# A change to a kernel

A Trainium2 kernel in Tile for eight cores. Each change is traced through the code before it is run; then its result is given, and at the end why.

## The inputs

From the reference program:

~~~python
kernel_name = 'mk_hybrid_d1_jaxref_r4_a27b57'
~~~

The reference program's inputs, by name, type and shape, before any split over the cores:

~~~text
L0_attn_a_x: bfloat16 [8, 512, 256]
L0_attn_a_Wq: bfloat16 [256, 256]
L0_attn_a_Wkv: bfloat16 [256, 256]
L0_attn_a_Wo: bfloat16 [256, 256]
L0_attn_a_bo: bfloat16 [256]
L0_attn_a_Wo0: bfloat16 [256, 256]
L0_attn_a_bo0: bfloat16 [256]
L0_attn_b_Wr: bfloat16 [256, 256]
L0_attn_b_Wk: bfloat16 [256, 256]
L0_attn_b_Wv: bfloat16 [256, 256]
L0_attn_b_Wg: bfloat16 [256, 256]
L0_attn_b_Wt: bfloat16 [256, 256]
L0_attn_b_Wa: bfloat16 [256, 256]
L0_attn_b_Wb: bfloat16 [256, 256]
L0_attn_b_Wo: bfloat16 [256, 256]
L0_attn_b_conv_w: bfloat16 [256, 1, 4]
L0_attn_b_base_decay: bfloat16 [256]
L0_attn_b_ln_weight: bfloat16 [256]
L0_ffn_w_up: bfloat16 [1024, 256]
L0_ffn_w_down: bfloat16 [256, 1024]
~~~

## The kernel

This version passes the check below. Parts that the changes do not touch are left out, as marked.

~~~python
import numpy as np
import ml_dtypes
import concourse.bass as bass
from concourse import mybir
from concourse.kernels.custom_comms.mesh import tile_mesh_allgather_device
A = mybir.AluOpType
F = mybir.ActivationFunctionType
X = mybir.AxisListType.X
f32 = mybir.dt.float32
# ... lines 10 to 16 stand in the diff
    a = ap.unsqueeze(axis)
    shape = list(a.shape)
    shape[axis] = n
    return a.to_broadcast(shape)
def _consts():
    p = np.arange(128)
    same = (p[:, None] // 16 == p[None, :] // 16).astype(np.float32)
    ident = np.eye(128, dtype=np.float32)
    ext = np.zeros((128, 16, 128), np.float32)
    for i in range(16):
        ext[:, i, :] = same * (p[None, :] % 16 == i)
# ... lines 28 to 41 left out
    first = b16(np.concatenate([ident, irep, masks.reshape(128, -1)], 1))
    late = b16(np.concatenate([-same, same / 16, ident * ehi, ident * (eps - ehi), np.ones((128, 128)), ext.reshape(128, -1)], 1))
    rot = np.concatenate([np.cos(fr), np.sin(fr), hm], 1).astype(np.float32)
    return first, late, rot
def kernel(tc, ins, outs):
    nc = tc.nc
    W = {k.replace("L0_", ""): v[:] for k, v in ins.items()}
    out = outs[0]
    first_np, late_np, rot_np = _consts()
    first_d = nc.inline_tensor(first_np, name="c_first")
# ... lines 52 to 57 stand in the diff
        early = ExitStack()
        ep = early.enter_context(tc.sbuf_pool(name="ep", bufs=1))
        xr = ep.tile([128, 4, 256], bf, name="xr")
        nc.sync.dma_start(out=xr[:], in_=W["attn_a_x"][0].rearrange("(a p) d -> p a d", p=128))
        wq = ep.tile([128, 2, 2, 256], bf, name="wq")
        nc.sync.dma_start(out=wq[:, 1], in_=W["attn_a_Wkv"].rearrange("(a p) d -> p a d", p=128))
        nc.sync.dma_start(out=wq[:, 0], in_=W["attn_a_Wq"].rearrange("(a p) d -> p a d", p=128))
        cf = cp.tile([128, first_np.shape[1]], bf, name="cf")
        nc.sync.dma_start(out=cf[:], in_=first_d[:, :])
        rot = ep.tile([128, rot_np.shape[1]], f32, name="rot")
        nc.sync.dma_start(out=rot[:], in_=rot_d[:, :])
        cl = cp.tile([128, late_np.shape[1]], bf, name="cl")
        tu = ep.tile([128, 2, 1024], bf, name="tu")
        td = ep.tile([128, 8, 256], bf, name="td")
        wbT = cp.tile([128, 8, 2, 256], bf, name="wbT")
# ... lines 73 to 75 left out
        for j, nm in enumerate(("Wb", "Wa", "Wv", "Wk", "Wt", "Wr", "Wg", "Wo")):
            nc.sync.dma_start_transpose(out=wbT[:, j], in_=W["attn_b_" + nm])
        wo = ep.tile([128, 2, 2, 256], bf, name="wo")
        for j, nm in enumerate(("attn_a_Wo0", "attn_a_Wo")):
# ... lines 80 to 89 left out
        lnw = cp.tile([128, 256], bf, name="lnw")
        nc.gpsimd.dma_start(out=lnw[:], in_=W["attn_b_ln_weight"].unsqueeze(0).to_broadcast([128, 256]))
        ident = cf[:, 0:128]
        irep = cf[0:64, 128:256]
        masks = cf[0:64, 256:1280].rearrange("p (m k) -> p m k", m=2)
        nblk, blk16, eI, eI2, ones = (cl[:, k * 128:(k + 1) * 128] for k in range(5))
        ext = cl[:, 640:640 + 2048].rearrange("p (i m) -> p i m", i=16)
# ... lines 97 to 101 left out
        def transposes(ps_pool, dst, srcs, eng):
# ... lines 103 to 106 left out
            src = pt[:, 0:n * 128]
            if len(dst.shape) == 3:
                src = src.rearrange("p (a b) -> p a b", a=dst.shape[1])
            if eng == "v":
                nc.vector.tensor_copy(out=dst, in_=src)
            else:
                nc.scalar.copy(out=dst, in_=src)
        def stats(xin):
            mv = sm.tile([128, 4, 2], f32, name="mv")
            st = sm.tile([128, 4, 6], f32, name="st")
            for t in range(4):
                nc.vector.bn_stats(out=st[:, t], in_=xin[:, t])
                nc.vector.bn_aggr(out=mv[:, t], in_=st[:, t])
            return mv
        def normalize(pool, xin, mv, r, nm):
            xn = pool.tile([128, 4, 256], bf, name=nm)
            for t in range(4):
                nc.vector.tensor_scalar(out=xn[:, t], in0=xin[:, t], scalar1=mv[:, t, 0:1], scalar2=r[:, t:t + 1], op0=A.subtract, op1=A.mult)
            return xn
        def to_T(pool, ps_pool, xn, nm):
            xT = pool.tile([128, 2, 512], bf, name=nm)
            for a in range(2):
                transposes(ps_pool, xT[:, a], [xn[:, t, a * 128:(a + 1) * 128] for t in range(4)], "v" if a else "s")
# ... lines 130 to 136 stand in the diff
            ap = es.enter_context(tc.sbuf_pool(name="ap", bufs=1))
            aw = es.enter_context(tc.sbuf_pool(name="aw", bufs=3))
            ps = es.enter_context(tc.psum_pool(name="ps", bufs=2))
            pss = es.enter_context(tc.psum_pool(name="pss", bufs=4))
            pso = es.enter_context(tc.psum_pool(name="pso", bufs=2))
            mv = stats(xr)
            r = sm.tile([128, 4], f32, name="lnr")
            nc.scalar.activation(out=r[:], in_=mv[:, :, 1], func=F.Sqrt, bias=EPS5)
            nc.vector.reciprocal(out=r[:], in_=r[:])
            xn = normalize(ap, xr, mv, r, "xna")
            xT = to_T(ap, ps, xn, "xTa")
# ... lines 148 to 150 left out
            nc.vector.tensor_scalar(out=rv[:, :, 0], in0=wv[:, :, 1], scalar1=-1.0, scalar2=None, op0=A.mult)
            nc.vector.tensor_copy(out=rv[:, :, 1], in_=wv[:, :, 0])
            qk = []
            for m in (1, 0):
                dst = ap.tile([128, 2, 512], bf, name=f"qk{m}")
                for g in range(2):
                    tt = []
                    for wsrc, tab in ((wq, cos), (wrot, sin)):
                        p_ = pss.tile([128, 512], f32, name="s_ps")
                        for a in range(2):
                            nc.tensor.matmul(p_[:], wsrc[:, m, a, g * 128:(g + 1) * 128], xT[:, a], start=(a == 0), stop=(a == 1))
                        t_ = aw.tile([128, 512], f32, name="rt")
# ... lines 163 to 168 left out
            for g in range(2):
                for h in range(8):
                    src = qT[:, g].rearrange("p (s q) -> p s q", s=8)
# ... lines 172 to 177 left out
            for nm, src, dst_ in (("u", tu, wuT), ("d", td, wdT)):
                fl, dst = src[:].rearrange("p a b -> p (a b)"), dst_[:].rearrange("p a b -> p (a b)")
                ac = ap.tile([128, 1], f32, name="ac" + nm)
                nc.scalar.activation(out=dst, in_=fl, func=F.Abs, accum_out=ac[:])
                p_ = pss.tile([128, 512], f32, name="s_ps")
# ... lines 183 to 220 left out
                    P = aw.tile([128, 4, 128], bf, name="P")
# ... lines 222 to 243 left out
        def ffn(xin, xout, tag):
            with ExitStack() as es:
                fp = es.enter_context(tc.sbuf_pool(name="fp" + tag, bufs=1))
                fw = es.enter_context(tc.sbuf_pool(name="fw" + tag, bufs=3))
                ps = es.enter_context(tc.psum_pool(name="fps" + tag, bufs=2))
                pso = es.enter_context(tc.psum_pool(name="fpo" + tag, bufs=1))
                mv = stats(xin)
                l = sm.tile([128, 4], f32, name="lnl")
                nc.scalar.activation(out=l[:], in_=mv[:, :, 1], func=F.Sqrt)
                vr = sm.tile([128, 4], f32, name="vr")
                nc.scalar.activation(out=vr[:], in_=mv[:, :, 1], func=F.Sqrt, bias=EPS5)
                r = sm.tile([128, 4], f32, name="ffr")
                nc.vector.scalar_tensor_tensor(out=r[:], in0=vr[:], scalar=1e-8, in1=l[:], op0=A.mult, op1=A.add)
                nc.vector.reciprocal(out=r[:], in_=r[:])
                xn = normalize(fp, xin, mv, r, "xnf")
                xT = to_T(fp, ps, xn, "xTf")
                hT = fp.tile([128, 8, 512], bf, name="hT")
                ssq = pso.tile([128, 4], f32, name="ssq")
                for f in range(8):
                    p_ = ps.tile([128, 512], f32, name="pp")
                    for a in range(2):
                        nc.tensor.matmul(p_[:], wuT[:, a, f * 128:(f + 1) * 128], xT[:, a], start=(a == 0), stop=(a == 1))
                    nc.scalar.activation(out=hT[:, f], in_=p_[:], func=F.Gelu)
                    h2 = fw.tile([128, 512], bf, name="h2")
                    nc.vector.tensor_tensor(out=h2[:], in0=hT[:, f], in1=hT[:, f], op=A.mult)
                    for t in range(4):
                        nc.tensor.matmul(ssq[:, t:t + 1], h2[:, t * 128:(t + 1) * 128], ones[:, 0:1], start=(f == 0 and t == 0), stop=(f == 7 and t == 3), skip_group_check=True)
                sc = sm.tile([128, 4], f32, name="fsc")
                nc.scalar.activation(out=sc[:], in_=ssq[:], func=F.Sqrt, scale=1.0 / 1024)
                nc.vector.tensor_scalar(out=sc[:], in0=sc[:], scalar1=1e-8, scalar2=None, op0=A.add)
                nc.vector.reciprocal(out=sc[:], in_=sc[:])
                for t in range(4):
                    p_ = ps.tile([128, 512], f32, name="pp")
                    for f in range(8):
                        nc.tensor.matmul(p_[:, 0:256], hT[:, f, t * 128:(t + 1) * 128], wdT[:, f], start=(f == 0), stop=(f == 7))
                    nc.vector.scalar_tensor_tensor(out=xout[:, t], in0=p_[:, 0:256], scalar=sc[:, t:t + 1], in1=xin[:, t], op0=A.mult, op1=A.add)
        ffn(x1, x2, "1")
        early.close()
        L, WU, S = 58, 48, 8
        T = L + WU
        CHUNKS = (0, 10, 22, 34, 46, 58)
        NFILL = 1
        C = 2 * S
        with ExitStack() as es:
            bp = es.enter_context(tc.sbuf_pool(name="bp", bufs=1))
            KK = bp.tile([128, L, 9, 2], bf, name="KK")
# ... lines 290 to 306 stand in the diff
                r = sm.tile([128, 4], f32, name="bR")
                nc.scalar.activation(out=r[:], in_=mv[:, :, 1], func=F.Sqrt, bias=EPS5)
                nc.vector.reciprocal(out=r[:], in_=r[:])
                xn = normalize(pp, x2, mv, r, "xnb")
                xT = pp.tile([128, 2, 515], bf, name="xTb")
                nc.vector.memset(xT[:, :, 0:3], 0.0)
                for a in range(2):
                    transposes(ps, xT[:, a, 3:515], [xn[:, t, a * 128:(a + 1) * 128] for t in range(4)], "v" if a else "s")
                def proj(j, g):
                    p_ = ps.tile([128, 512], f32, name="pp")
                    for a in range(2):
                        nc.tensor.matmul(p_[:], wbT[:, j, a, g * 128:(g + 1) * 128], xT[:, a, 3:515], start=(a == 0), stop=(a == 1))
                    return p_
                def perm(ap_, dst, g):
                    nt = 8 * L
                    yield ap_[:, 0:nt].rearrange("p (s l) -> p l s", l=L), dst[:, :, 0:8, g], lambda o: o[:, 0:nt].rearrange("p (s l) -> p l s", l=L)
                    yield ap_[:, nt:512], dst[:, 0:512 - nt, 8, g], lambda o: o[:, nt:512]
                ebd = pp.tile([128, 2], f32, name="ebd")
                nc.scalar.activation(out=ebd[:], in_=bd[:], func=F.Exp, scale=-1.0)
                for g in range(2):
                    p_ = proj(4, g)
# ... lines 328 to 334 left out
                    p_ = proj(3, g)
                    for src, dst, _ in perm(p_[:], kL, g):
                        nc.scalar.copy(out=dst, in_=src)
                    p_ = proj(2, g)
# ... lines 339 to 342 left out
                for lo, hi in zip(CHUNKS, CHUNKS[1:]):
                    for k, t_ in enumerate((KV, WR)):
                        for h in range(8):
                            src = bcast(kd[k, h * 16:(h + 1) * 16, lo:hi].rearrange("i l c -> i (l c)"), 16, 0)
                            (nc.sync if h % 2 else nc.sync).dma_start(out=t_[h * 16:(h + 1) * 16, :, lo:hi].rearrange("p i l c -> p i (l c)"), in_=src)
                for g in range(2):
                    p_ = proj(0, g)
# ... lines 350 to 354 left out
                    for src, dst, v_ in perm(p2[:], BB, g):
                        nc.vector.tensor_tensor(out=dst, in0=src, in1=v_(kf[:]), op=A.mult)
                    for j, dst in ((5, rT), (6, gT)):
                        p_ = proj(j, g)
                        th = pw.tile([128, 512], f32, name="th")
                        nc.scalar.activation(out=th[:], in_=p_[:], func=F.Tanh, scale=0.5)
                        nc.gpsimd.tensor_scalar(out=dst[:, g], in0=th[:], scalar1=0.5, scalar2=0.5, op0=A.mult, op1=A.add)
                dg = pp.tile([128, 2, 4, 128], bf, name="dg")
                cs = pp.tile([128, 2, 4], f32, name="cs")
                nc.vector.tensor_scalar(out=cs[:], in0=cw[:], scalar1=0.1, scalar2=None, op0=A.mult)
                for a in range(2):
                    for k in range(4):
                        nc.gpsimd.tensor_scalar(out=dg[:, a, k], in0=ident, scalar1=cs[:, a, k:k + 1], scalar2=None, op0=A.mult)
                for t in range(4):
                    p_ = ps.tile([128, 512], f32, name="pp")
                    for a in range(2):
                        for k in range(4):
                            nc.tensor.matmul(p_[:, a * 128:(a + 1) * 128], xT[:, a, t * 128 + k:t * 128 + k + 128], dg[:, a, k], start=(k == 0), stop=(k == 3))
# ... lines 373 to 621 stand in the diff
            (nc.sync, nc.scalar)[b % 2].dma_start(out=out[b].rearrange("(a p) d -> p a d", p=128), in_=every[:, b].rearrange("p (a d) -> p a d", a=4))
~~~

## The check

Each version is built for the chip and then run in the instruction-level simulator with its race detector on. The run must end, and the outputs must be finite and agree with the reference within bounds. A version can fail by a data race, a semaphore race, a deadlock, NaN or inf, wrong values, a read of memory that it has not written, or a refusal by the build. The simulator fills memory that was never written with NaN and refuses most reads of bytes that still belong to an earlier tile. Tile gives a tile its slot at its first write; tiles of one tag take their slots in the order in which the code first writes them, while other ready work may be reordered; a deadlock over slots is found when the kernel is built.

## Change 1, to the kernel above

~~~diff
--- before.py
+++ after.py
@@ -10,7 +10,8 @@
 bf = mybir.dt.bfloat16
 u16 = mybir.dt.uint16
 NEG = -1.0e30
-HTOL2, HMAX = 0.25e10, 573.0
+HTOL, HMAX = 0.5e5, 573.0
+GROUPS = (0, 16, 30, 42, 50, 54)
 def input_shard_spec():
     return {"L0_attn_a_x": (("core_a", "core_b", "hbm"), None, None)}
 def bcast(ap, n, axis):
@@ -52,6 +53,7 @@
     late_d = nc.inline_tensor(late_np, name="c_late")
     rot_d = nc.inline_tensor(rot_np, name="c_rot")
     from contextlib import ExitStack
+    from types import SimpleNamespace
     with ExitStack() as top:
         cp = top.enter_context(tc.sbuf_pool(name="cp", bufs=1))
         sm = top.enter_context(tc.sbuf_pool(name="sm", bufs=2))
@@ -130,7 +132,8 @@
             return xT
         x1 = ep.tile([128, 4, 256], f32, name="x1")
         x2 = cp.tile([128, 4, 256], f32, name="x2")
-        x3 = cp.tile([128, 4, 256], f32, name="x3")
+        x3 = x2
+        mine = cp.tile([128, 4, 256], bf, name="mine")
         wuT = cp.tile([128, 2, 1024], bf, name="wuT")
         wdT = cp.tile([128, 8, 256], bf, name="wdT")
         with ExitStack() as es:
@@ -290,17 +293,17 @@
             BB = bp.tile([128, L, 9, 2], bf, name="BB")
             rT = bp.tile([128, 2, 512], bf, name="rT")
             gT = bp.tile([128, 2, 512], bf, name="gT")
-            kL = bp.tile([128, L, 9, 2], bf, name="kL")
             vL = bp.tile([128, L, 9, 2], bf, name="vL")
-            wL = bp.tile([128, L, 9, 2], bf, name="wL")
             KV = bp.tile([128, 16, L, 18], bf, name="KV")
             WR = bp.tile([128, 16, L, 18], bf, name="WR")
             xg = bp.tile([128, 4, 256], f32, name="xg")
             kd = nc.dram_tensor("kd", [2, 128, L, 18], bf)
-            for t_ in (kL, vL, wL):
-                nc.gpsimd.memset(t_[:, WU:L, 8, :], 0.0)
             with ExitStack() as e2:
                 pp = e2.enter_context(tc.sbuf_pool(name="pp", bufs=1))
+                kL = pp.tile([128, L, 9, 2], bf, name="kL")
+                wL = pp.tile([128, L, 9, 2], bf, name="wL")
+                for t_ in (kL, vL, wL):
+                    nc.gpsimd.memset(t_[:, WU:L, 8, :], 0.0)
                 pw = e2.enter_context(tc.sbuf_pool(name="pw", bufs=2))
                 ps = e2.enter_context(tc.psum_pool(name="bps", bufs=2))
                 mv = stats(x2)
@@ -373,249 +376,275 @@
                     nc.vector.tensor_tensor(out=xg[:, t], in0=p_[:, 0:256], in1=xn[:, t], op=A.add)
                     nc.gpsimd.tensor_tensor(out=xg[:, t], in0=xg[:, t], in1=x2[:, t], op=A.add)
             oT = bp.tile([128, 2, 512], bf, name="oTb")
+            keep = bp.tile([128, 6, 16, C], bf, name="keep")
+            env = SimpleNamespace()
+            E_ = mybir.EngineType
+            ENGINES = {E_.PE, E_.DVE, E_.Activation, E_.Pool}
+            def scan_pools(es_, tag, first):
+                env.hp = es_.enter_context(tc.sbuf_pool(name="hp" + tag, bufs=1))
+                env.hr = es_.enter_context(tc.sbuf_pool(name="hr" + tag, bufs=2))
+                env.sw = es_.enter_context(tc.sbuf_pool(name="sw" + tag, bufs=3))
+                env.sx = es_.enter_context(tc.sbuf_pool(name="sx" + tag, bufs=2))
+                pp_ = es_.enter_context(tc.psum_pool(name="sp" + tag, bufs=1))
+                if first:
+                    env.H0 = env.hp.tile([128, 2, WU, 16, 8], bf, name="H0")
+                env.warm = pp_.tile([128, 512], f32, name="warm")
+                env.Pt = [pp_.tile([128, 16, 8], f32, name=f"P{x}") for x in range(2)]
+                env.Ut = [pp_.tile([128, 16, 8], f32, name=f"U{x}") for x in range(2)]
+                env.Qt = [pp_.tile([128, 2, 16, 8], f32, name=f"Q{x}") for x in range(2)]
+                env.xt = pp_.tile([128, 2, 256], f32, name="xt")
+            def kv_unit(ch, i, n=1):
+                lo, hi = CHUNKS[ch:ch + 2]
+                v = KV[:, i:i + n, lo:hi].rearrange("p i l c -> p i (l c)")
+                nc.vector.tensor_tensor(out=v, in0=v, in1=bcast(vL[:, lo:hi].rearrange("p l s g -> p (l s g)"), n, 1), op=A.mult)
+            def col(tile_, x, tau):
+                q, l = divmod(tau, L)
+                return tile_[:, :, l, 2 * q + 8 * x:2 * q + 8 * x + 8]
+            def colb(tile_, x, tau):
+                q, l = divmod(tau, L)
+                return bcast(tile_[:, l].rearrange("p s g -> p (s g)")[:, 2 * q + 8 * x:2 * q + 8 * x + 8], 16, 1)
+            def extract(Hu, Hd, n, parts):
+                for k, H in enumerate((Hu, Hd)):
+                    for i in range(16):
+                        yield "pe"
+                        rhs = H(i)
+                        o_ = env.xt[:, k, 0:n]
+                        if len(rhs.shape) == 4:
+                            o_ = o_.rearrange("p (a l c) -> p a l c", a=2, c=8)
+                        else:
+                            o_ = o_.rearrange("p (l c) -> p l c", c=2)
+                        nc.tensor.matmul(o_, ext[:, i], rhs, start=(i == 0), stop=(i == 15), skip_group_check=True)
+                rd = env.hp.tile([128, 256], f32, name="rd")
+                for k in range(0, n, 28):
+                    yield "dve"
+                    nc.vector.reciprocal(out=rd[:, k:min(n, k + 28)], in_=env.xt[:, 1, k:min(n, k + 28)])
+                yield "dve"
+                of = env.hp.tile([128, 256], f32, name="of")
+                nc.vector.scalar_tensor_tensor(out=of[:, 0:n], in0=env.xt[:, 0, 0:n], scalar=16e-5, in1=rd[:, 0:n], op0=A.mult, op1=A.mult)
+                for src, dst, rr in parts(of[:, 0:n]):
+                    yield "dve"
+                    nc.vector.tensor_tensor(out=dst, in0=src, in1=rr, op=A.mult)
+            def parts0(of):
+                for g in range(2):
+                    yield of.rearrange("p (l g) -> p g l", g=2)[:, g], oT[:, g, 0:WU], rT[:, g, 0:WU]
+            def parts1(k, n):
+                def f(of):
+                    for g in range(2):
+                        v = lambda t_: t_[:, g, WU:512].rearrange("p (a s l) -> p a s l", a=2, l=L)[:, :, :, k:k + n]
+                        o = of.rearrange("p (a l s g) -> p g a s l", a=2, s=4, g=2)[:, g]
+                        yield o, v(oT), v(rT)
+                return f
+            class Side:
+                def __init__(self):
+                    self.q, self.kind = [], None
+                def add(self, gen):
+                    self.q.append(gen)
+                    if len(self.q) == 1:
+                        self.kind = next(gen)
+                def go(self, kind, n=1):
+                    k = 0
+                    while self.q and k < n and (kind is None or self.kind == kind):
+                        try:
+                            self.kind = next(self.q[0])
+                        except StopIteration:
+                            self.q.pop(0)
+                            self.kind = next(self.q[0]) if self.q else None
+                        k += 1
+                    return k
+            class Stream:
+                def __init__(self, x, u, ed):
+                    self.x, self.u, self.ed = x, u, ed
+                    self.dprev = None
+                def t(self, nm, dt=bf):
+                    pool = env.sw if nm in ("u", "ed", "sr", "z", "ws") else env.sx
+                    return pool.tile([128, 16, 8], dt, name=f"{nm}{self.x}")[:]
+            def run(t0, t1, ust, edst, first):
+                side, hist = Side(), {}
+                todo = [(ch, i) for ch in range(1, 5) for i in range(16)] if first else []
+                st = [Stream(x, ust[x], edst[x]) for x in range(2)]
+                def ring(k, x, tau):
+                    g = max(k_ for k_ in range(len(GROUPS)) if GROUPS[k_] <= tau - WU)
+                    if g not in hist:
+                        n = (GROUPS + (L,))[g + 1] - GROUPS[g]
+                        pool, z_, n = (env.hr, "", 16) if n > 8 else (env.hp, str(g), n)
+                        hist[g] = [pool.tile([128, 2, n, 16, 8], bf, name=nm + z_) for nm in ("HU", "HD")]
+                    return hist[g][k][:, x, tau - WU - GROUPS[g]]
+                def place(k, s_, tau, nm):
+                    if tau >= WU:
+                        return ring(k, s_.x, tau)
+                    if first and s_.x == 0:
+                        return env.H0[:, k, tau]
+                    return s_.t(nm)
+                def rescale(tau):
+                    return tau % 4 == 3 and tau - 1 > t0
+                def kv_at(s_, tau):
+                    return s_.kv if rescale(tau) else col(KV, s_.x, tau)
+                def half(X, tau, Y, ytau):
+                    go = X is not None and tau < t1
+                    fin = Y is not None and ytau < t1
+                    if X is not None:
+                        sq = X.t("sq")
+                        fresh = tau > t0
+                        if fresh:
+                            X.u = place(0, X, tau, "u")
+                        nc.scalar.activation(out=sq, in_=env.Ut[X.x][:] if fresh else X.u, func=F.Square)
+                        if fresh:
+                            nc.scalar.copy(out=X.u, in_=env.Ut[X.x][:])
+                        if rescale(tau):
+                            edr = X.t("edr")
+                            nc.vector.tensor_tensor(out=edr, in0=X.ed, in1=X.rho, op=A.mult)
+                            X.ed = edr
+                    if Y is not None:
+                        Dp = env.Qt[Y.x][:, 1]
+                        nc.tensor.matmul(Dp, ident, Y.ed, start=True, stop=False, skip_group_check=True)
+                        nc.tensor.matmul(Dp, ident, Y.sr, start=False, stop=True, skip_group_check=True)
+                        edo = place(1, Y, ytau, "ed")
+                        nc.scalar.activation(out=edo, in_=Dp, func=F.Copy, scale=1e-5)
+                        Y.ed = edo
+                    if X is not None:
+                        Q = env.Qt[X.x][:, 0]
+                        nc.tensor.matmul(Q, blk16, sq, start=True, stop=True, skip_group_check=True)
+                        X.sr = X.t("sr")
+                        nc.scalar.activation(out=X.sr, in_=Q, func=F.Sqrt)
+                    if fin:
+                        dk = Y.t("dk")
+                        nc.vector.tensor_tensor(out=dk, in0=Y.sr, in1=kv_at(Y, ytau + 1), op=A.mult)
+                        pb = Y.t("pb")
+                        nc.vector.tensor_tensor(out=pb, in0=env.Pt[Y.x][:], in1=Y.bb if rescale(ytau + 1) else colb(BB, Y.x, ytau + 1), op=A.mult)
+                        U = env.Ut[Y.x]
+                        nc.tensor.matmul(U[:], ident, Y.z, start=True, stop=False)
+                        nc.tensor.matmul(U[:], ident, Y.ws, start=False, stop=False)
+                        nc.tensor.matmul(U[:], ident, dk, start=False, stop=False)
+                        nc.tensor.matmul(U[:], ident, pb, start=False, stop=True)
+                    if go:
+                        m = X.t("m")
+                        nc.vector.tensor_tensor(out=m, in0=X.u, in1=colb(KK, X.x, tau + 1), op=A.mult)
+                        nc.tensor.matmul(env.Pt[X.x][:], nblk, m, start=True, stop=True)
+                    if go and rescale(tau + 2):
+                        rt = X.t("rho", u16)
+                        nc.vector.tensor_scalar(out=rt, in0=X.ed.bitcast(u16), scalar1=-1.0, scalar2=30376.0, op0=A.mult, op1=A.add)
+                        X.rho, X.wr, X.kv = rt.bitcast(bf), X.t("wr"), X.t("kv")
+                        nc.vector.tensor_tensor(out=X.wr, in0=X.rho, in1=col(WR, X.x, tau + 2), op=A.mult)
+                        nc.vector.tensor_tensor(out=X.kv, in0=X.rho, in1=col(KV, X.x, tau + 2), op=A.mult)
+                        busy = True
+                    else:
+                        busy = False
+                    if go and rescale(tau + 1):
+                        X.bb = X.t("bb")
+                        nc.vector.tensor_tensor(out=X.bb, in0=X.rho, in1=colb(BB, X.x, tau + 1), op=A.mult)
+                    if todo and tau >= CHUNKS[todo[0][0] - 1] and tau >= 1 and not busy:
+                        kv_unit(*todo.pop(0))
+                    elif not busy:
+                        side.go("dve")
+                    if go:
+                        X.ws, X.z = X.t("ws"), X.t("z")
+                        nc.gpsimd.tensor_tensor(out=X.ws, in0=X.u, in1=X.wr if rescale(tau + 1) else col(WR, X.x, tau + 1), op=A.mult)
+                        nc.gpsimd.tensor_tensor(out=X.z, in0=X.ed, in1=kv_at(X, tau + 1), op=A.mult)
+                    k = side.go("pe", 4)
+                    if X is not None:
+                        for _ in range(NFILL - k):
+                            nc.tensor.matmul(env.warm[:, 0:128], blk16, sq, start=True, stop=True)
+                    if X is not None and (tau == t1 or (first and tau == WU - 1)):
+                        o = 0 if tau < t1 else 3
+                        for j, t_ in enumerate((X.u, X.ed)):
+                            nc.gpsimd.tensor_copy(out=keep[:, o + j, :, 8 * X.x:8 * X.x + 8], in_=t_)
+                    if Y is not None:
+                        if (first and ytau == WU - 1) or ytau == t1:
+                            nc.gpsimd.tensor_copy(out=keep[:, 2 if ytau < t1 else 5, :, 8 * Y.x:8 * Y.x + 8], in_=edo)
+                    if Y is not None and Y.x == 1:
+                        if first and ytau == WU - 1:
+                            side.add(extract(lambda i: env.H0[:, 0, :, i, 0:2], lambda i: env.H0[:, 1, :, i, 0:2], 2 * WU, parts0))
+                        for k, (lo, hi) in enumerate(zip(GROUPS, GROUPS[1:] + (L,))):
+                            if ytau - WU == hi - 1:
+                                hu, hd = hist[k]
+                                n = hi - lo
+                                side.add(extract(lambda i, hu=hu, n=n: hu[:, :, 0:n, i, :], lambda i, hd=hd, n=n: hd[:, :, 0:n, i, :], 16 * n, parts1(lo, n)))
+                for tau in range(t0, t1 + 1):
+                    half(st[0], tau, st[1] if tau > t0 else None, tau - 1)
+                    half(st[1], tau, st[0], tau)
+                half(None, t1, st[1], t1)
+                side.go(None, 1000)
+            def handoff_flag(tag, ps_, eng):
+                ck = bp.tile([128, 3, 16, C - 2], f32, name="ck")
+                lo, hi = keep[:, :, :, 0:C - 2], keep[:, :, :, 2:C]
+                tt = lambda o, a, b, op: eng.tensor_tensor(out=ck[:, o], in0=a, in1=b, op=op)
+                tt(0, hi[:, 0], lo[:, 5], A.mult)
+                tt(1, lo[:, 3], hi[:, 2], A.mult)
+                tt(2, hi[:, 2], lo[:, 5], A.mult)
+                tt(0, ck[:, 0], ck[:, 1], A.subtract)
+                eng.tensor_scalar(out=ck[:, 2], in0=ck[:, 2], scalar1=HTOL, scalar2=None, op0=A.mult)
+                tt(2, ck[:, 2], ck[:, 2], A.mult)
+                tt(1, ck[:, 0], ck[:, 0], A.mult)
+                nc.vector.tensor_tensor(out=ck[:, 1], in0=ck[:, 1], in1=ck[:, 2], op=A.is_gt)
+                fl = bp.tile([128, 2], f32, name="fl")
+                nc.vector.tensor_reduce(out=fl[:, 0:1], in_=ck[:, 1].rearrange("p i c -> p (i c)"), op=A.add, axis=X)
+                nc.vector.tensor_reduce(out=ck[:, 0, :, 0:2], in_=ck[:, 1].rearrange("p i (s g) -> p i g s", g=2), op=A.add, axis=X)
+                nc.vector.tensor_reduce(out=fl[:, 1:2], in_=ck[:, 0, :, 0:2], op=A.max, axis=mybir.AxisListType.XY)
+                nc.vector.tensor_scalar(out=fl[:, 1:2], in0=fl[:, 1:2], scalar1=2.5, scalar2=1e5, op0=A.is_gt, op1=A.mult)
+                fb = bp.tile([128, 1], bf, name="fb")
+                nc.vector.tensor_tensor(out=fb[:], in0=fl[:, 0:1], in1=fl[:, 1:2], op=A.add)
+                p_ = ps_.tile([128, 1], f32, name="fp" + tag)
+                nc.tensor.matmul(p_[:], ones, fb[:], start=True, stop=True)
+                fi = bp.tile([1, 1], mybir.dt.int32, name="fi" + tag)
+                nc.vector.tensor_scalar(out=fi[:], in0=p_[0:1, 0:1], scalar1=HMAX, scalar2=None, op0=A.is_gt)
+                return fi
+            def load_flag(fi):
+                return nc.values_load(fi[0:1, 0:1], min_val=0, max_val=1)
+            def redo():
+                fu = env.hp.tile([128, 2, 2, 16, 8], bf, name="fu")
+                for k in range(2):
+                    nc.vector.tensor_copy(out=keep[:, k, :, 2:C], in_=keep[:, 3 + k, :, 0:C - 2])
+                    for x in range(2):
+                        nc.vector.tensor_copy(out=fu[:, k, x], in_=keep[:, k, :, 8 * x:8 * x + 8])
+                nc.vector.tensor_copy(out=keep[:, 2, :, 2:C], in_=keep[:, 5, :, 0:C - 2])
+                with tc.manual_schedule(engines=ENGINES):
+                    run(WU - 1, T - 1, (fu[:, 0, 0], fu[:, 0, 1]), (fu[:, 1, 0], fu[:, 1, 1]), False)
+            def output(tag):
+                with ExitStack() as e2:
+                    pw = e2.enter_context(tc.sbuf_pool(name="ow" + tag, bufs=2))
+                    ps = e2.enter_context(tc.psum_pool(name="ops" + tag, bufs=2))
+                    og = pw.tile([128, 2, 512], bf, name="og")
+                    nc.vector.tensor_tensor(out=og[:], in0=oT[:], in1=gT[:], op=A.mult)
+                    for t in range(4):
+                        p_ = ps.tile([128, 512], f32, name="pp")
+                        for g in range(2):
+                            nc.tensor.matmul(p_[:, 0:256], og[:, g, t * 128:(t + 1) * 128], wbT[:, 7, g], start=(g == 0), stop=(g == 1))
+                        jk = pw.tile([128, 256], f32, name="jk")
+                        ss = pw.tile([128, 1], f32, name="ss")
+                        nc.scalar.activation(out=jk[:], in_=p_[:, 0:256], func=F.Square, accum_out=ss[:])
+                        nc.scalar.activation(out=ss[:], in_=ss[:], func=F.Sqrt, scale=1.0 / 256)
+                        nc.vector.tensor_scalar(out=ss[:], in0=ss[:], scalar1=1e-6, scalar2=None, op0=A.add)
+                        nc.vector.reciprocal(out=ss[:], in_=ss[:])
+                        y = pw.tile([128, 256], f32, name="y")
+                        nc.vector.scalar_tensor_tensor(out=y[:], in0=p_[:, 0:256], scalar=ss[:], in1=lnw[:], op0=A.mult, op1=A.mult)
+                        nc.vector.tensor_tensor(out=x3[:, t], in0=y[:], in1=xg[:, t], op=A.add)
+                ffn(x3, mine, tag)
             with ExitStack() as e2:
-                hp_ = e2.enter_context(tc.sbuf_pool(name="hp", bufs=1))
-                hr = e2.enter_context(tc.sbuf_pool(name="hr", bufs=2))
-                sw = e2.enter_context(tc.sbuf_pool(name="sw", bufs=3))
-                ps1 = e2.enter_context(tc.psum_pool(name="sp1", bufs=1))
-                H0 = hp_.tile([128, 2, WU, 16, 8], bf, name="H0")
-                keep = hp_.tile([128, 6, 16, C], bf, name="keep")
-                warm = ps1.tile([128, 512], f32, name="warm")
-                Pt = [ps1.tile([128, 16, 8], f32, name=f"P{x}") for x in range(2)]
-                Ut = [ps1.tile([128, 16, 8], f32, name=f"U{x}") for x in range(2)]
-                Qt = [ps1.tile([128, 2, 16, 8], f32, name=f"Q{x}") for x in range(2)]
-                xt = ps1.tile([128, 2, 256], f32, name="xt")
-                def kv_unit(ch, i, n=1):
-                    lo, hi = CHUNKS[ch:ch + 2]
-                    v = KV[:, i:i + n, lo:hi].rearrange("p i l c -> p i (l c)")
-                    nc.vector.tensor_tensor(out=v, in0=v, in1=bcast(vL[:, lo:hi].rearrange("p l s g -> p (l s g)"), n, 1), op=A.mult)
-                def col(tile_, x, tau):
-                    q, l = divmod(tau, L)
-                    return tile_[:, :, l, 2 * q + 8 * x:2 * q + 8 * x + 8]
-                def colb(tile_, x, tau):
-                    q, l = divmod(tau, L)
-                    return bcast(tile_[:, l].rearrange("p s g -> p (s g)")[:, 2 * q + 8 * x:2 * q + 8 * x + 8], 16, 1)
-                def extract(Hu, Hd, n, parts):
-                    for k, H in enumerate((Hu, Hd)):
-                        for i in range(16):
-                            yield "pe"
-                            rhs = H(i)
-                            o_ = xt[:, k, 0:n]
-                            if len(rhs.shape) == 4:
-                                o_ = o_.rearrange("p (a l c) -> p a l c", a=2, c=8)
-                            else:
-                                o_ = o_.rearrange("p (l c) -> p l c", c=2)
-                            nc.tensor.matmul(o_, ext[:, i], rhs, start=(i == 0), stop=(i == 15), skip_group_check=True)
-                    rd = hp_.tile([128, 256], f32, name="rd")
-                    for k in range(0, n, 22):
-                        yield "dve"
-                        nc.vector.reciprocal(out=rd[:, k:min(n, k + 22)], in_=xt[:, 1, k:min(n, k + 22)])
-                    yield "dve"
-                    of = hp_.tile([128, 256], f32, name="of")
-                    nc.vector.scalar_tensor_tensor(out=of[:, 0:n], in0=xt[:, 0, 0:n], scalar=16e-5, in1=rd[:, 0:n], op0=A.mult, op1=A.mult)
-                    for src, dst, rr in parts(of[:, 0:n]):
-                        yield "dve"
-                        nc.vector.tensor_tensor(out=dst, in0=src, in1=rr, op=A.mult)
-                def parts0(of):
-                    for g in range(2):
-                        yield of.rearrange("p (l g) -> p g l", g=2)[:, g], oT[:, g, 0:WU], rT[:, g, 0:WU]
-                def parts1(k, n):
-                    def f(of):
-                        for g in range(2):
-                            v = lambda t_: t_[:, g, WU:512].rearrange("p (a s l) -> p a s l", a=2, l=L)[:, :, :, k * 16:k * 16 + n]
-                            o = of.rearrange("p (a l s g) -> p g a s l", a=2, s=4, g=2)[:, g]
-                            for a in range(2):
-                                yield o[:, a], v(oT)[:, a], v(rT)[:, a]
-                    return f
-                class Side:
-                    def __init__(self):
-                        self.q, self.kind = [], None
-                    def add(self, gen):
-                        self.q.append(gen)
-                        if len(self.q) == 1:
-                            self.kind = next(gen)
-                    def go(self, kind, n=1):
-                        k = 0
-                        while self.q and k < n and (kind is None or self.kind == kind):
-                            try:
-                                self.kind = next(self.q[0])
-                            except StopIteration:
-                                self.q.pop(0)
-                                self.kind = next(self.q[0]) if self.q else None
-                            k += 1
-                        return k
-                class Stream:
-                    def __init__(self, x, u, ed):
-                        self.x, self.u, self.ed = x, u, ed
-                        self.dprev = None
-                    def t(self, nm, dt=bf):
-                        return sw.tile([128, 16, 8], dt, name=f"{nm}{self.x}")[:]
-                def run(t0, t1, ust, edst, first):
-                    side, hist = Side(), {}
-                    todo = [(ch, i) for ch in range(1, 5) for i in range(16)] if first else []
-                    st = [Stream(x, ust[x], edst[x]) for x in range(2)]
-                    def ring(k, x, tau):
-                        g = (tau - WU) // 16
-                        if g not in hist:
-                            hist[g] = (hr.tile([128, 2, 16, 16, 8], bf, name="HU"), hr.tile([128, 2, 16, 16, 8], bf, name="HD"))
-                        return hist[g][k][:, x, (tau - WU) % 16]
-                    def place(k, s_, tau, nm):
-                        if tau >= WU:
-                            return ring(k, s_.x, tau)
-                        if first and s_.x == 0:
-                            return H0[:, k, tau]
-                        return s_.t(nm)
-                    def rescale(tau):
-                        return tau % 4 == 3 and tau - 1 > t0
-                    def kv_at(s_, tau):
-                        return s_.kv if rescale(tau) else col(KV, s_.x, tau)
-                    def half(X, tau, Y, ytau):
-                        go = X is not None and tau < t1
-                        fin = Y is not None and ytau < t1
-                        if X is not None:
-                            sq = X.t("sq")
-                            fresh = tau > t0
-                            if fresh:
-                                X.u = place(0, X, tau, "u")
-                            nc.scalar.activation(out=sq, in_=Ut[X.x][:] if fresh else X.u, func=F.Square)
-                            if fresh:
-                                nc.scalar.copy(out=X.u, in_=Ut[X.x][:])
-                            if rescale(tau):
-                                edr = X.t("edr")
-                                nc.vector.tensor_tensor(out=edr, in0=X.ed, in1=X.rho, op=A.mult)
-                                X.ed = edr
-                        if Y is not None:
-                            Dp = Qt[Y.x][:, 1]
-                            nc.tensor.matmul(Dp, ident, Y.ed, start=True, stop=False, skip_group_check=True)
-                            nc.tensor.matmul(Dp, ident, Y.sr, start=False, stop=True, skip_group_check=True)
-                            edo = place(1, Y, ytau, "ed")
-                            nc.scalar.activation(out=edo, in_=Dp, func=F.Copy, scale=1e-5)
-                            Y.ed = edo
-                        if X is not None:
-                            Q = Qt[X.x][:, 0]
-                            nc.tensor.matmul(Q, blk16, sq, start=True, stop=True, skip_group_check=True)
-                            X.sr = X.t("sr")
-                            nc.scalar.activation(out=X.sr, in_=Q, func=F.Sqrt)
-                        if fin:
-                            dk = Y.t("dk")
-                            nc.vector.tensor_tensor(out=dk, in0=Y.sr, in1=kv_at(Y, ytau + 1), op=A.mult)
-                            pb = Y.t("pb")
-                            nc.vector.tensor_tensor(out=pb, in0=Pt[Y.x][:], in1=Y.bb if rescale(ytau + 1) else colb(BB, Y.x, ytau + 1), op=A.mult)
-                            U = Ut[Y.x]
-                            nc.tensor.matmul(U[:], ident, Y.z, start=True, stop=False)
-                            nc.tensor.matmul(U[:], ident, Y.ws, start=False, stop=False)
-                            nc.tensor.matmul(U[:], ident, dk, start=False, stop=False)
-                            nc.tensor.matmul(U[:], ident, pb, start=False, stop=True)
-                        if go:
-                            m = X.t("m")
-                            nc.vector.tensor_tensor(out=m, in0=X.u, in1=colb(KK, X.x, tau + 1), op=A.mult)
-                            nc.tensor.matmul(Pt[X.x][:], nblk, m, start=True, stop=True)
-                        if go and rescale(tau + 2):
-                            rt = X.t("rho", u16)
-                            nc.vector.tensor_scalar(out=rt, in0=X.ed.bitcast(u16), scalar1=-1.0, scalar2=30376.0, op0=A.mult, op1=A.add)
-                            X.rho, X.wr, X.kv = rt.bitcast(bf), X.t("wr"), X.t("kv")
-                            nc.vector.tensor_tensor(out=X.wr, in0=X.rho, in1=col(WR, X.x, tau + 2), op=A.mult)
-                            nc.vector.tensor_tensor(out=X.kv, in0=X.rho, in1=col(KV, X.x, tau + 2), op=A.mult)
-                            busy = True
-                        else:
-                            busy = False
-                        if go and rescale(tau + 1):
-                            X.bb = X.t("bb")
-                            nc.vector.tensor_tensor(out=X.bb, in0=X.rho, in1=colb(BB, X.x, tau + 1), op=A.mult)
-                        if todo and tau >= CHUNKS[todo[0][0] - 1] and tau >= 1 and not busy:
-                            kv_unit(*todo.pop(0))
-                        elif not busy:
-                            side.go("dve")
-                        if go:
-                            X.ws, X.z = X.t("ws"), X.t("z")
-                            nc.gpsimd.tensor_tensor(out=X.ws, in0=X.u, in1=X.wr if rescale(tau + 1) else col(WR, X.x, tau + 1), op=A.mult)
-                            nc.gpsimd.tensor_tensor(out=X.z, in0=X.ed, in1=kv_at(X, tau + 1), op=A.mult)
-                        k = side.go("pe", 2)
-                        if X is not None:
-                            for _ in range(NFILL - k):
-                                nc.tensor.matmul(warm[:, 0:128], blk16, sq, start=True, stop=True)
-                        if X is not None and (tau == t1 or (first and tau == WU - 1)):
-                            o = 0 if tau < t1 else 3
-                            for j, t_ in enumerate((X.u, X.ed)):
-                                nc.gpsimd.tensor_copy(out=keep[:, o + j, :, 8 * X.x:8 * X.x + 8], in_=t_)
-                        if Y is not None:
-                            if (first and ytau == WU - 1) or ytau == t1:
-                                nc.gpsimd.tensor_copy(out=keep[:, 2 if ytau < t1 else 5, :, 8 * Y.x:8 * Y.x + 8], in_=edo)
-                        if Y is not None and Y.x == 1:
-                            if first and ytau == WU - 1:
-                                side.add(extract(lambda i: H0[:, 0, :, i, 0:2], lambda i: H0[:, 1, :, i, 0:2], 2 * WU, parts0))
-                            k, n = divmod(ytau - WU, 16)
-                            if ytau >= WU and (n == 15 or ytau == t1):
-                                hu, hd = hist[k]
-                                side.add(extract(lambda i, hu=hu, n=n: hu[:, :, 0:n + 1, i, :], lambda i, hd=hd, n=n: hd[:, :, 0:n + 1, i, :], 16 * (n + 1), parts1(k, n + 1)))
-                    for tau in range(t0, t1 + 1):
-                        half(st[0], tau, st[1] if tau > t0 else None, tau - 1)
-                        half(st[1], tau, st[0], tau)
-                    half(None, t1, st[1], t1)
-                    side.go(None, 1000)
+                scan_pools(e2, "a", True)
                 kv_unit(0, 0, 16)
-                ed0 = hp_.tile([128, 16, 8], bf, name="ed0")
+                ed0 = env.hp.tile([128, 16, 8], bf, name="ed0")
                 nc.vector.memset(ed0[:], 1e-5)
-                nc.vector.tensor_copy(out=H0[:, 0, 0], in_=col(KV, 0, 0))
-                E_ = mybir.EngineType
-                with tc.manual_schedule(engines={E_.PE, E_.DVE, E_.Activation, E_.Pool}):
-                    run(0, T - 1, (H0[:, 0, 0], col(KV, 1, 0)), (ed0[:], ed0[:]), True)
-                def handoff_flag(k):
-                    ck = hp_.tile([128, 3, 16, C - 2], f32, name="ck")
-                    lo, hi = keep[:, :, :, 0:C - 2], keep[:, :, :, 2:C]
-                    nc.vector.tensor_tensor(out=ck[:, 0], in0=hi[:, 0], in1=lo[:, 5], op=A.mult)
-                    nc.vector.tensor_tensor(out=ck[:, 1], in0=lo[:, 3], in1=hi[:, 2], op=A.mult)
-                    nc.vector.tensor_tensor(out=ck[:, 2], in0=hi[:, 2], in1=lo[:, 5], op=A.mult)
-                    nc.vector.tensor_tensor(out=ck[:, 0], in0=ck[:, 0], in1=ck[:, 1], op=A.subtract)
-                    nc.vector.scalar_tensor_tensor(out=ck[:, 2], in0=ck[:, 2], scalar=HTOL2, in1=ck[:, 2], op0=A.mult, op1=A.mult)
-                    nc.vector.tensor_tensor(out=ck[:, 1], in0=ck[:, 0], in1=ck[:, 0], op=A.mult)
-                    nc.vector.tensor_tensor(out=ck[:, 1], in0=ck[:, 1], in1=ck[:, 2], op=A.is_gt)
-                    fl = sw.tile([128, 2], f32, name="fl")
-                    nc.vector.tensor_reduce(out=fl[:, 0:1], in_=ck[:, 1].rearrange("p i c -> p (i c)"), op=A.add, axis=X)
-                    nc.vector.tensor_reduce(out=ck[:, 0, :, 0:2], in_=ck[:, 1].rearrange("p i (s g) -> p i g s", g=2), op=A.add, axis=X)
-                    nc.vector.tensor_reduce(out=fl[:, 1:2], in_=ck[:, 0, :, 0:2], op=A.max, axis=mybir.AxisListType.XY)
-                    nc.vector.tensor_scalar(out=fl[:, 1:2], in0=fl[:, 1:2], scalar1=2.5, scalar2=1e5, op0=A.is_gt, op1=A.mult)
-                    fb = sw.tile([128, 1], bf, name="fb")
-                    nc.vector.tensor_tensor(out=fb[:], in0=fl[:, 0:1], in1=fl[:, 1:2], op=A.add)
-                    p_ = warm
-                    nc.tensor.matmul(p_[:, 0:1], ones, fb[:], start=True, stop=True)
-                    fi = hp_.tile([1, 1], mybir.dt.int32, name=f"fi{k}")
-                    nc.vector.tensor_scalar(out=fi[:], in0=p_[0:1, 0:1], scalar1=HMAX, scalar2=None, op0=A.is_gt)
-                    return nc.values_load(fi[0:1, 0:1], min_val=0, max_val=1)
-                def redo():
-                    fu = hp_.tile([128, 2, 2, 16, 8], bf, name="fu")
-                    for k in range(2):
-                        nc.vector.tensor_copy(out=keep[:, k, :, 2:C], in_=keep[:, 3 + k, :, 0:C - 2])
-                        for x in range(2):
-                            nc.vector.tensor_copy(out=fu[:, k, x], in_=keep[:, k, :, 8 * x:8 * x + 8])
-                    nc.vector.tensor_copy(out=keep[:, 2, :, 2:C], in_=keep[:, 5, :, 0:C - 2])
-                    with tc.manual_schedule(engines={E_.PE, E_.DVE, E_.Activation, E_.Pool}):
-                        run(WU - 1, T - 1, (fu[:, 0, 0], fu[:, 0, 1]), (fu[:, 1, 0], fu[:, 1, 1]), False)
-                with tc.If(handoff_flag(0) > 0):
+                nc.vector.tensor_copy(out=env.H0[:, 0, 0], in_=col(KV, 0, 0))
+                with tc.manual_schedule(engines=ENGINES):
+                    run(0, T - 1, (env.H0[:, 0, 0], col(KV, 1, 0)), (ed0[:], ed0[:]), True)
+            with ExitStack() as e2:
+                fps = e2.enter_context(tc.psum_pool(name="fga", bufs=1))
+                fi = handoff_flag("a", fps, nc.gpsimd)
+                output("2")
+            with tc.If(load_flag(fi) > 0):
+                with ExitStack() as e2:
+                    scan_pools(e2, "b", False)
                     redo()
-                    with tc.If(handoff_flag(1) > 0):
-                        with tc.For_i(0, S - 2, 1):
+                with ExitStack() as e2:
+                    fps = e2.enter_context(tc.psum_pool(name="fgb", bufs=1))
+                    fi2 = handoff_flag("b", fps, nc.vector)
+                with tc.If(load_flag(fi2) > 0):
+                    with tc.For_i(0, S - 2, 1):
+                        with ExitStack() as e2:
+                            scan_pools(e2, "c", False)
                             redo()
-            with ExitStack() as e2:
-                pw = e2.enter_context(tc.sbuf_pool(name="ow", bufs=2))
-                ps = e2.enter_context(tc.psum_pool(name="ops", bufs=2))
-                nc.vector.tensor_tensor(out=oT[:], in0=oT[:], in1=gT[:], op=A.mult)
-                for t in range(4):
-                    p_ = ps.tile([128, 512], f32, name="pp")
-                    for g in range(2):
-                        nc.tensor.matmul(p_[:, 0:256], oT[:, g, t * 128:(t + 1) * 128], wbT[:, 7, g], start=(g == 0), stop=(g == 1))
-                    jk = pw.tile([128, 256], f32, name="jk")
-                    ss = pw.tile([128, 1], f32, name="ss")
-                    nc.scalar.activation(out=jk[:], in_=p_[:, 0:256], func=F.Square, accum_out=ss[:])
-                    nc.scalar.activation(out=ss[:], in_=ss[:], func=F.Sqrt, scale=1.0 / 256)
-                    nc.vector.tensor_scalar(out=ss[:], in0=ss[:], scalar1=1e-6, scalar2=None, op0=A.add)
-                    nc.vector.reciprocal(out=ss[:], in_=ss[:])
-                    y = pw.tile([128, 256], f32, name="y")
-                    nc.vector.scalar_tensor_tensor(out=y[:], in0=p_[:, 0:256], scalar=ss[:], in1=lnw[:], op0=A.mult, op1=A.mult)
-                    nc.vector.tensor_tensor(out=x3[:, t], in0=y[:], in1=xg[:, t], op=A.add)
+                output("3")
         lp = top.enter_context(tc.sbuf_pool(name="lp", bufs=1))
-        mine = lp.tile([128, 4, 256], bf, name="mine")
-        ffn(x3, mine, "2")
         every = lp.tile([128, 8, 1024], bf, name="every")
         tile_mesh_allgather_device(tc, every[:], mine[:].rearrange("p a b -> p (a b)"), "R p f -> S p R f", replica_groups=[list(range(8))])
         for b in range(8):
~~~

### Trace

1. Hunks in order.
 - Constants: `HTOL2` becomes `HTOL`, and `GROUPS` is new.
 - Import: `SimpleNamespace`.
 - `x3` aliases `x2`; `mine` moves to `cp`.
 - `kL` and `wL`, with the three memsets, move to `pp`.
 - `keep`, `ck`, `fl`, `fb` and `fi` go to `bp`. Scan pools open per scope, and short-lived stream tags go to `sx` with 2 buffers.
 - `ring` uses uneven groups, reciprocals go in chunks of 28, `parts1` is no longer split over `a`, and `side.go("pe", 4)` replaces 2.
 - The flag arithmetic goes partly to gpsimd. `output("2")` and its ffn run before the If, and `output("3")` runs inside it.

2. SBUF space, in bytes per partition.
 - `cp`: cf 2560, cl 5376, wbT 8192, lnw 512, x2 4096, mine 2048, wuT 4096, wdT 4096. Sum 30976.
 - `sm`, visible tags: (32+96+6·32)·2 = 640.
 - `bp`: KK, BB, vL at 2088 padded to 2112 each, 6336. rT, gT, oT 6144. KV and WR 2·33408 = 66816. xg 4096, keep 3072, ck 2688, four small tiles 128. Sum 89280.
 - Scope "a" `hp`: H0 24576, rd and of 2048, ed0 256, HU3/HD3 8192, groups 4 and 5 4096 each. Sum 43264.
 - `hr`: 2 tags·2·8192 = 32768.
 - `sw` has u1, ed1 and sr, z, ws for both streams, 8·256·3 = 6144. `sx` has 18·256·2 = 9216.
 - Total 212288 against about 212,800. That leaves about 500 bytes for tiles in left-out lines, such as `cw`, `bd` and whatever holds `EPS5`. `cw` [2,4] f32 and `bd` [2] f32, if stored so, pad to 32 each. The printed total fits; the unseen remainder cannot be settled.

3. Does the old total, formed the same way, agree with a fitting kernel? cp 33024, sm 640, bp 87616, hp 33728, hr 32768, sw 27·256·3+192 = 20928. Sum 208704, so it fits with about 4100 spare. That bounds unseen tiles by about 4100, not by about 500, and some risk of refusal remains.

4. Other scopes. "b" and "c" drop H0 and add fu 1024 and ed0, so they are far smaller. The ffn beside `bp` needs xnf 2048, xTf 2048, hT 8192 and h2 3·1024, about 15 KiB over 120896. The projection scope adds kL and wL, 4224, with no H0 or ring present. Space is only tight in "a".

5. PSUM. `scan_pools`: warm, P0, P1, U0, U1, Q0, Q1, xt make eight banks. `fga` opens after that stack closes, taking 1 bank, with `ops` at 2 and then the ffn pools. The scan pools in the If open after `fga` has closed. `fgb` opens after "b" closes, and "c" after `fgb`. Eight is never exceeded by the printed tags.

6. Can `hr` with two buffers deadlock in the manual schedule? Group 0 covers tau 48–63, group 1 64–77, group 2 78–89; the others have their own tags in `hp`.
 - `extract` for H0 is added at the end of half A48. Its 32 matmuls at 4 per half end in A52. Then 4+1+2 = 7 DVE steps, skipping busy tau 53, end in B56.
 - Group 0 is added in A64; its PE reads end in A68; DVE has 10+1+2 = 13 steps, ending in B76.
 - Group 2 first writes `HU` in A78, in the slot of group 0, whose last reader was traced in A68. The wait points backwards in program order, so no cycle forms.

7. Tail of the run. Group 1 is added in A78: reads end A82, its 11 DVE steps B88. Group 2, added in A90, ends its 10 DVE steps in A100. Group 3 waits in `side.q` from A98 and starts in A100, then 4 (A102) and 5 follow. Group 5 has hi = 58, so it is added at `ytau == 105` = T−1 in `half(None, ...)`, and `side.go(None, 1000)` drains everything: at most three queues of about 45 steps.

8. Does the `elif` starve the side work? `todo` chunk 4 begins at tau 34. Two units per tau, none at 37 and 41, gives 16 by tau 43, before reading l = 46. After that the DVE slot is free for `side.go("dve")`.

9. `sx` with two buffers. `sq`, `m`, `dk` and `pb` are read within their own or the next half, before a second successor. `rho`, `wr`, `kv`, `bb`, `edr` are renewed once in four tau. `rho` from tau 1 mod 4 is last read at tau+2 for `edr`; `edr` as `Y.ed` is read in the following half. Every slot wait again points to an earlier instruction.

10. Shapes. In `parts1`, `t_[:, g, WU:512]` has 464 = 2·4·58 columns, and `k:k + n` now takes element offsets, `lo` being passed directly. For lo=30, n=12 the slice is 30:42. The source (a l s g) gives 2·12·4·2 = 192 = 16n. The matmul output (a l c) is 2·n·8, the same order since c = (s g). The largest, 256, fills `xt[:, k]`. Operand `[128,2,4,n]` has three free dims; the Trainium skill's page on DVE scalar operands calls the layout of tensor_tensor three 3-D patterns, which this meets when partitions are carried apart.

11. xt accumulation: k=0 finishes all 16 matmuls before k=1's start clears the bank's bits, and data stays. The next extraction's first matmul overwrites `xt` only after DVE reads traced earlier, which Tile orders. `range(NFILL - k)` with k=4 is empty, harmless.

12. Flag arithmetic: (c·5e4)² = 2.5e9·c², the former `HTOL2`·c². The gpsimd operands `keep` and `ck` are SBUF. The PSUM read of `p_` stays on vector. `keep` slots 0–5 are written for both streams: `o + j` gives 0, 1, 3, 4, and `edo` gives 2 and 5. No unwritten column.

13. Stale data through aliasing? `x3 = x2`: x2's last other reader is `in1=x2[:, t]` into xg, before `output` writes `x3`. `output` reads only xg, oT, gT, lnw. Since `og` is now separate, oT keeps its ungated columns 0:48 for `output("3")`, and redo rewrites 48:512. `mine` is fully written by ffn "2", and again by "3".

14. `kL` and `wL` are not named after `e2`; `kv_unit` reads `vL` in `bp`. The loads of `kd` are inside `e2`. The lines writing kd are left out, but stand in the same block. Reusing kL's space for scan tiles is ordered by its tile release.

15. Control flow. `fi` lives in `bp`, so `load_flag(fi)` after `output("2")` still finds it. Pools "b", fgb and "c" open and close inside their block or loop body. `fu` is filled from `keep` before `run(WU - 1, ...)`; there `place(1, Y, 47)` falls to `sw`, and from 48 on to the ring. Nothing is read unwritten.

16. Weighing: no race, stale read or slot cycle follows from the printed lines. The riskiest new access is group 2's reuse of the `HU` slot, closed by `k = side.go("pe", 4)`, which finishes the reads by A68. The remaining danger is about 500 bytes of margin in scope "a", where unseen small tiles could bring a refusal. The forecast is a pass, with H as the alternative.

Verdict before the run: it passes the check (chance of passing: 75 in 100).

### Result

The version passed the check.

## Why change 1 passed

A near version deadlocked:

~~~text
concourse.bass_interp.DeadlockException: Deadlock detected!
Tile HD_7252 (needed by I-7287, InstActivation from kernel.py::498) is waiting for a slot of tag 'HD' (without tag= or offset=, a tile's tag is its name) of pool 'hra' (bufs=2); all of that tag's slots are held by HD_6540, HD_7012.
If the tiles on a line above must be live at the same time, raise bufs= for their tag or give some of them another tag.
Core 0, ins I-7290, InstActivation from kernel.py::504 deadlocked waiting for instruction I-7287, InstActivation from kernel.py::498 to start in instruction I-7290
[cut]
~~~

From that version to this one (the hunks that bear on the fault; 4 others are left out):

~~~diff
--- before.py
+++ after.py
@@ -464,5 +466,7 @@
                     g = max(k_ for k_ in range(len(GROUPS)) if GROUPS[k_] <= tau - WU)
                     if g not in hist:
-                        hist[g] = (env.hr.tile([128, 2, 16, 16, 8], bf, name="HU"), env.hr.tile([128, 2, 16, 16, 8], bf, name="HD"))
+                        n = (GROUPS + (L,))[g + 1] - GROUPS[g]
+                        pool, z_, n = (env.hr, "", 16) if n > 8 else (env.hp, str(g), n)
+                        hist[g] = [pool.tile([128, 2, n, 16, 8], bf, name=nm + z_) for nm in ("HU", "HD")]
                     return hist[g][k][:, x, tau - WU - GROUPS[g]]
                 def place(k, s_, tau, nm):
~~~

The easiest place to break is the slot turnover of the `HU`/`HD` history near the end of `run`. `GROUPS` gives sizes 16, 14, 12, 8, 4, 4, while extraction runs from one queue. The first scan's extraction of group 2 takes its tenth vector step in the stream-0 half of tau 100. Only then does group 3 start, at `side.go("pe", 4)`, and its 32 matmuls last to the stream-1 half of tau 103.

Group 5 is first written at tau 102. In the near version all six groups shared `HU` and `HD` in `env.hr` with two buffers, so group 5 needed group 3's slots. The 16 `HU` reads are issued by the end of tau 101. The `HD` reads are not: `edo = place(1, Y, ytau, "ed")` in the stream-1 half of tau 102 comes with 12 of them still later in program order. The activation waits for a slot whose readers stand behind it.

The message names exactly tag `HD` of pool `hra`. Its holders HD_6540 and HD_7012 and the waiter HD_7252 are likely groups 3, 4 and 5: the gaps 472 and 240 fit 8 and 4 steps.

`pool, z_, n = (env.hr, "", 16) if n > 8 else (env.hp, str(g), n)` gives groups 3 to 5 tags of their own. The rule comes from the message and the stated slot behaviour.

On a chip. No chip run of this version is shown, and a pass in the simulator leaves that open.

The trace in hindsight. The forecast was right. Step 6 decided it, with "the others have their own tags", but did not test what that prevents.

Step 16 is false in "The riskiest new access is group 2's reuse of the `HU` slot": group 0's reads end in A68, ten tau before A78. The tight one is group 5's `HD` at B102, with 12 of group 3's reads still to come, closed by the separate tags and not by `side.go("pe", 4)`, which the near version also had.

Step 7 is false in "about 45 steps": groups 3, 4 and 5 have 40, 38 and 38. Its start of group 3 in A100 is right and held the key. Step 13 is incomplete in "`output` reads only xg, oT, gT, lnw": its matmuls also read `wbT[:, 7, g]`, which nothing rewrites, so the conclusion stands.

The doubt over the margin in steps 2 and 3, resting on left-out tiles, is settled: the version fits.

To carry over. When history groups of shrinking size share a rotating tag and are drained by one rate-limited queue, check for the last, shortest groups, tag by tag, that every read of the tile being replaced is issued before the new tile's first write.
